# Moving the Vector engine's quantisation-constant and table setup from before the first attention group into that group

A Trainium2 kernel in raw Bass, reviewed for correctness before it was run.

## The reference

~~~python
import numpy as np
import jax
import jax.numpy as jnp
def _softmax(x, axis=-1):
    return jax.nn.softmax(x, axis=axis)
def _gelu(x):
    return jax.nn.gelu(x, approximate=True)
def _silu(x):
    return jax.nn.silu(x)
def _sigmoid(x):
    return jax.nn.sigmoid(x)
def _layernorm(x, axis=-1, eps=1e-05):
    m = jnp.mean(x, axis=axis, keepdims=True)
    v = jnp.var(x, axis=axis, keepdims=True)
    return (x - m) / jnp.sqrt(v + eps)
def _scatter_add(tgt, idx, src, axis=0):
    return tgt.at[idx].add(src)
def _segment_sum(src, seg, n):
    return jax.ops.segment_sum(src, seg, n)
kernel_name = 'mk_decoder_postln_d1_seqx_r4_370b8a'
def setup_inputs(seed: int=0):
    np.random.seed(seed)
    _w = jnp.asarray
    def _rec_inputs():
        import jax
        import jax.numpy as jnp
        _rk = jax.random.key(seed)
        x = -0.000125 + 0.9999 * jax.random.normal(jax.random.fold_in(_rk, 1), (2, 512, 1024), jnp.float32)
        _lenS = 512 - jax.random.randint(jax.random.fold_in(_rk, 7), (2,), 0, max(1, 512 // 4) + 1, jnp.int32)
        _lenS2 = 1024 - jax.random.randint(jax.random.fold_in(_rk, 8), (2,), 0, max(1, 1024 // 4) + 1, jnp.int32)
        _ctx_4096P = jax.random.normal(jax.random.fold_in(_rk, 11), (2, 16, 1024), jnp.float32)
        _ctx_4096c = jax.random.dirichlet(jax.random.fold_in(_rk, 511), 0.3 * jnp.ones((16,), jnp.float32), (2, 1024))
        _ctx_4096t = jnp.einsum('bsk,bkd->bsd', _ctx_4096c, _ctx_4096P)
        _ctx_4096t = _ctx_4096t * jax.lax.rsqrt(jnp.mean(jnp.square(_ctx_4096t)) + 1e-12) * 0.953939
        ctx_4096 = -5.72187e-05 + 0.999849 * (_ctx_4096t + 0.3 * jax.random.normal(jax.random.fold_in(_rk, 611), (2, 1024, 1024), jnp.float32))
        return (x, ctx_4096)
    x, ctx_4096 = _rec_inputs()
    def _L0_attn_setup():
        import jax, jax.numpy as jnp
        import numpy as np
        B, S, D = (2, 256, 1024)
        H, KVH, HD = (32, 8, 128)
        GROUPS = H // KVH
        LAT, LH = (256, 32)
        THETA = 10000.0
        SCALE = 1.0 / float(np.sqrt(HD))
        def _rope_cos_sin(seq_len, head_dim, theta):
            inv_freq = 1.0 / theta ** (jnp.arange(0, head_dim, 2, dtype=jnp.float32) / head_dim)
            t = jnp.arange(seq_len, dtype=jnp.float32)
            freqs = jnp.outer(t, inv_freq)
            emb = jnp.concatenate([freqs, freqs], axis=-1)
            return (jnp.cos(emb), jnp.sin(emb))
        def _rotate_half(x):
            h = x.shape[-1] // 2
            return jnp.concatenate([-x[..., h:], x[..., :h]], axis=-1)
        def _apply_rope(x, cos, sin):
            return x * cos[None, None] + _rotate_half(x) * sin[None, None]
        def _causal_attn(q, k, v, scale):
            s = jnp.einsum('bhqd,bhkd->bhqk', q, k) * scale
            mask = jnp.tril(jnp.ones((q.shape[2], k.shape[2]), dtype=bool))
            s = jnp.where(mask[None, None], s, jnp.finfo(s.dtype).min)
            p = jax.nn.softmax(s, axis=-1)
            return jnp.einsum('bhqk,bhkd->bhqd', p, v)
        key = jax.random.key(seed)
        ks = jax.random.split(key, 9)
        sd = 0.02
        mk = lambda k, shape: jax.random.normal(k, shape, dtype=jnp.float32) * sd
        return {'hidden_states': jax.random.normal(ks[0], (B, S, D), dtype=jnp.float32), 'w_q': mk(ks[1], (D, H * HD)), 'w_k': mk(ks[2], (D, KVH * HD)), 'w_v': mk(ks[3], (D, KVH * HD)), 'w_o': mk(ks[4], (H * HD, D)), 'w_lq': mk(ks[5], (D, LAT)), 'w_lk': mk(ks[6], (LAT, LH * HD)), 'w_lv': mk(ks[7], (D, LH * HD)), 'w_lo': mk(ks[8], (LH * HD, D))}
    _L0_attn_all = _L0_attn_setup()
    _L0_attn_in = {k: v for k, v in _L0_attn_all.items() if k in ('w_q', 'w_k', 'w_v', 'w_o', 'w_lq', 'w_lk', 'w_lv', 'w_lo')}
    del _L0_attn_all
    def _L0_xattn_setup():
        import jax, jax.numpy as jnp
        import numpy as np
        QMIN = 0.0
        QMAX = 255.0
        def fake_quant(x, scale, zp):
            s = scale.reshape(())
            z = zp.reshape(())
            q = jnp.clip(jnp.round(x / s + z), QMIN, QMAX)
            return (q - z) * s
        key = jax.random.key(seed)
        k1, k2 = jax.random.split(key)
        B, M, K, N = (4, 512, 1024, 1024)
        x1 = jax.random.normal(k1, (B, M, K), dtype=jnp.float32)
        x2 = jax.random.normal(k2, (B, K, N), dtype=jnp.float32)
        x1_scale = jnp.full((1,), 8.0 / 255.0, dtype=jnp.float32)
        x1_zp = jnp.full((1,), 128.0, dtype=jnp.float32)
        x2_scale = jnp.full((1,), 8.0 / 255.0, dtype=jnp.float32)
        x2_zp = jnp.full((1,), 128.0, dtype=jnp.float32)
        return {'x1': x1, 'x2': x2, 'x1_scale': x1_scale, 'x1_zp': x1_zp, 'x2_scale': x2_scale, 'x2_zp': x2_zp}
    _L0_xattn_all = _L0_xattn_setup()
    _L0_xattn_in = {k: v for k, v in _L0_xattn_all.items() if k in ('x1_scale', 'x1_zp', 'x2_scale', 'x2_zp')}
    del _L0_xattn_all
    def _L0_ffn_setup():
        import jax, jax.numpy as jnp
        import numpy as np
        FP8_MAX = 448.0
        EPS = 1e-12
        key = jax.random.key(seed)
        kx, kw = jax.random.split(key)
        x = jax.random.normal(kx, (8, 512, 1024), dtype=jnp.float32)
        weight = jax.random.normal(kw, (1024, 1024), dtype=jnp.float32) * 0.02
        return {'x': x, 'weight': weight}
    _L0_ffn_all = _L0_ffn_setup()
    _L0_ffn_in = {k: v for k, v in _L0_ffn_all.items() if k in ('weight',)}
    del _L0_ffn_all
    return {'x': x, 'ctx_4096': ctx_4096, 'L0_attn_w_q': _L0_attn_in['w_q'], 'L0_attn_w_k': _L0_attn_in['w_k'], 'L0_attn_w_v': _L0_attn_in['w_v'], 'L0_attn_w_o': _L0_attn_in['w_o'], 'L0_attn_w_lq': _L0_attn_in['w_lq'], 'L0_attn_w_lk': _L0_attn_in['w_lk'], 'L0_attn_w_lv': _L0_attn_in['w_lv'], 'L0_attn_w_lo': _L0_attn_in['w_lo'], 'L0_xattn_x1_scale': _L0_xattn_in['x1_scale'], 'L0_xattn_x1_zp': _L0_xattn_in['x1_zp'], 'L0_xattn_x2_scale': _L0_xattn_in['x2_scale'], 'L0_xattn_x2_zp': _L0_xattn_in['x2_zp'], 'L0_ffn_weight': _L0_ffn_in['weight']}
def reference(x, ctx_4096, L0_attn_w_q, L0_attn_w_k, L0_attn_w_v, L0_attn_w_o, L0_attn_w_lq, L0_attn_w_lk, L0_attn_w_lv, L0_attn_w_lo, L0_xattn_x1_scale, L0_xattn_x1_zp, L0_xattn_x2_scale, L0_xattn_x2_zp, L0_ffn_weight):
    import jax
    import jax.numpy as jnp
    def _L0_attn_ref(hidden_states, w_q, w_k, w_v, w_o, w_lq, w_lk, w_lv, w_lo):
        import jax, jax.numpy as jnp
        import numpy as np
        B, S, D = (2, 256, 1024)
        H, KVH, HD = (32, 8, 128)
        GROUPS = H // KVH
        LAT, LH = (256, 32)
        THETA = 10000.0
        SCALE = 1.0 / float(np.sqrt(HD))
        def _rope_cos_sin(seq_len, head_dim, theta):
            inv_freq = 1.0 / theta ** (jnp.arange(0, head_dim, 2, dtype=jnp.float32) / head_dim)
            t = jnp.arange(seq_len, dtype=jnp.float32)
            freqs = jnp.outer(t, inv_freq)
            emb = jnp.concatenate([freqs, freqs], axis=-1)
            return (jnp.cos(emb), jnp.sin(emb))
        def _rotate_half(x):
            h = x.shape[-1] // 2
            return jnp.concatenate([-x[..., h:], x[..., :h]], axis=-1)
        def _apply_rope(x, cos, sin):
            return x * cos[None, None] + _rotate_half(x) * sin[None, None]
        def _causal_attn(q, k, v, scale):
            s = jnp.einsum('bhqd,bhkd->bhqk', q, k) * scale
            mask = jnp.tril(jnp.ones((q.shape[2], k.shape[2]), dtype=bool))
            s = jnp.where(mask[None, None], s, jnp.finfo(s.dtype).min)
            p = jax.nn.softmax(s, axis=-1)
            return jnp.einsum('bhqk,bhkd->bhqd', p, v)
        x = hidden_states
        bsz, q_len, _ = x.shape
        q = (x @ w_q).reshape(bsz, q_len, H, HD).transpose(0, 2, 1, 3)
        k = (x @ w_k).reshape(bsz, q_len, KVH, HD).transpose(0, 2, 1, 3)
        v = (x @ w_v).reshape(bsz, q_len, KVH, HD).transpose(0, 2, 1, 3)
        lq = x @ w_lq
        lk = (lq @ w_lk).reshape(bsz, q_len, LH, HD).transpose(0, 2, 1, 3)
        lv = (x @ w_lv).reshape(bsz, q_len, LH, HD).transpose(0, 2, 1, 3)
        cos, sin = _rope_cos_sin(q_len, HD, THETA)
        q = _apply_rope(q, cos, sin)
        k = _apply_rope(k, cos, sin)
        lk = _apply_rope(lk, cos, sin)
        k = jnp.repeat(k, GROUPS, axis=1)
        v = jnp.repeat(v, GROUPS, axis=1)
        attn = _causal_attn(q, k, v, SCALE)
        lat = _causal_attn(q, lk, lv, SCALE)
        attn = attn.transpose(0, 2, 1, 3).reshape(bsz, q_len, H * HD)
        lat = lat.transpose(0, 2, 1, 3).reshape(bsz, q_len, LH * HD)
        return attn @ w_o + lat @ w_lo
    def _L0_xattn_ref(x1, x2, x1_scale, x1_zp, x2_scale, x2_zp):
        import jax, jax.numpy as jnp
        import numpy as np
        QMIN = 0.0
        QMAX = 255.0
        def fake_quant(x, scale, zp):
            s = scale.reshape(())
            z = zp.reshape(())
            q = jnp.clip(jnp.round(x / s + z), QMIN, QMAX)
            return (q - z) * s
        q1 = fake_quant(x1, x1_scale, x1_zp)
        q2 = fake_quant(x2, x2_scale, x2_zp)
        return jnp.matmul(q1, q2)
    def _L0_ffn_ref(x, weight):
        import jax, jax.numpy as jnp
        import numpy as np
        FP8_MAX = 448.0
        EPS = 1e-12
        B, S, K = x.shape
        N = weight.shape[1]
        x2 = x.reshape(-1, K)
        x_scale = FP8_MAX / jnp.maximum(jnp.max(jnp.abs(x2)), EPS)
        w_scale = FP8_MAX / jnp.maximum(jnp.max(jnp.abs(weight)), EPS)
        x_sim = jnp.clip(x2 * x_scale, -FP8_MAX, FP8_MAX)
        w_sim = jnp.clip(weight * w_scale, -FP8_MAX, FP8_MAX)
        out = x_sim @ w_sim * (1.0 / (x_scale * w_scale))
        return out.reshape(B, S, N)
    x = _layernorm(x + _L0_attn_ref(x, L0_attn_w_q, L0_attn_w_k, L0_attn_w_v, L0_attn_w_o, L0_attn_w_lq, L0_attn_w_lk, L0_attn_w_lv, L0_attn_w_lo), axis=-1)
    x = _layernorm(x + _L0_xattn_ref(x, ctx_4096, L0_xattn_x1_scale, L0_xattn_x1_zp, L0_xattn_x2_scale, L0_xattn_x2_zp), axis=-1)
    x = _layernorm(x + _L0_ffn_ref(x, L0_ffn_weight), axis=-1)
    return x
_drawn_inputs = setup_inputs
def setup_inputs(seed=0):
    import zlib
    import numpy as np
    out = dict(_drawn_inputs(seed))
    spreads = {}
    factors = {'L0_attn_w_lq': 3.773, 'L0_attn_w_lk': 3.731}
    for name, (base, spread) in spreads.items():
        noise = np.random.default_rng([zlib.crc32(name.encode()), seed]).standard_normal(out[name].shape)
        drawn = base * np.exp(spread * noise) if base else spread * noise
        out[name] = jnp.asarray(drawn.astype(out[name].dtype))
    for name, factor in factors.items():
        out[name] = (out[name] * factor).astype(out[name].dtype)
    return out
~~~

## The kernel before

This version passed the check below.

Parts that the change does not touch are left out, as marked.

~~~python
from contextlib import ExitStack
import numpy as np
import concourse.bass as bass
from concourse import mybir
ALU = mybir.AluOpType
ACT = mybir.ActivationFunctionType
F32 = mybir.dt.float32
F32R = mybir.dt.float32r
BF16 = mybir.dt.bfloat16
RMAX = bass.bass_isa.ReduceOp.max
P = 128
B, S, D = 2, 512, 1024
H, KVH, HD = 32, 8, 128
HG = H // KVH
LAT = 256
SC = 1024
FFN = 1024
KT = D // P
TT = S // P
N = 512
EPS = 1e-5
THETA = 10000.0
SCALE = 1.0 / float(np.sqrt(HD))
MASKED = -3.0e38
QMIN, QMAX = 0.0, 255.0
ROUND = 1.5 * 2.0 ** 23
FP8_MAX, ABS_EPS = 448.0, 1e-12
C_LK, C_KV, C_Q, C_LV, C_PREV, C_OWN, CHUNKS = 0, 2, 6, 14, 22, 30, 38
C_LQ = 4
C_TAIL = 8
PER_BATCH = C_LQ + KVH * CHUNKS + C_TAIL
RAW, SPLIT = 4, 6
AHEAD = 4
RAW_SLOT = [c % 4 if c < 32 else (c - 32) % 3 for c in range(CHUNKS)]
SPLIT_SLOT = [c % 6 if c < 18 else (c - 18) % 5 for c in range(CHUNKS)]
LQ_POS, TAIL_POS = 8, 0
FIRST_PARTS = [(), (), (), (), (), (8,), (), (9,), (), (10,), (), (11,), (12,), (13,), (14,), (15,)]
CROSS_PARTS = {1: (0, 0), 2: (0, 1), 3: (1, 0), 4: (1, 1)}
UNITS = 8
ROPES = 2 * HG + 1
TRI = [(3, 0, 0, 512), (2, 1, 512, 384), (0, 2, 896, 128), (1, 2, 1024, 256)]
PAIR_AT = 256
PT = [(0, 0, 0, 512), (1, 1, 512, 384), (3, 1, 896, 128), (2, 2, 1024, 256)]
SPW = 1280
PT_BANKS = [(0, 0, 512), (1, 512, 512), (2, 1024, 256)]
# ... lines 46 to 62 left out
RAW_BACK, SPLIT_BACK, RAW_USE = distances(RAW_SLOT), distances(SPLIT_SLOT), nth_use()
RAW_PER_GROUP = [RAW_SLOT.count(s) for s in range(RAW)]
# ... lines 65 to 71 left out
def program(nc, wstream, xt, x, ctxt, wf, cos, sin, mask, ident, quant, out):
    ctx = ExitStack()
    with ctx:
        def sem(name):
            return ctx.enter_context(nc.semaphore(name))
        r_dram = nc.dram_tensor("r_scratch", (2, P, TT, N), F32, kind="Internal").ap()
        q2_dram = nc.dram_tensor("q2_scratch", (2 * B * KT, P, N), BF16, kind="Internal").ap()
        wf_hi_dram, wf_lo_dram = (nc.dram_tensor(n, (2 * KT, P, N), F32, kind="Internal").ap()
                                  for n in ("wf_hi_scratch", "wf_lo_scratch"))
        NT = B * TT
        def sb(name, shape, dt, stack=ctx):
            return stack.enter_context(nc.sbuf_tensor(name, shape, dt))
# ... lines 84 to 143 left out
        BANK_A = [ctx.enter_context(nc.psum_tensor(f"bank_a{i}", [P, N], F32)) for i in range(4)]
        BANK_B = [ctx.enter_context(nc.psum_tensor(f"bank_b{i}", [P, N], F32)) for i in range(4)]
# ... lines 146 to 229 left out
        def _(sp):
# ... lines 231 to 244 left out
            def load_wf(b, g, j):
                G = g + KVH * b
# ... lines 247 to 254 left out
            def pieces(b, g, c):
                G = g + KVH * b
# ... lines 257 to 278 left out
            for c in range(C_LQ):
                load_first(sp, 2 * c)
                load(0, 0, c - C_LQ, LQ_POS + c, chunk(0, 0, c - C_LQ))
            sp.dma_start(qv[:], quant).then_inc(qv_in, 16)
            for b in range(B):
                last = KVH - 1 if b == B - 1 else KVH
                for c in range(CHUNKS):
                    load(b, 0, c, c, chunk(b, 0, c))
                    if b == 0 and c == 3:
                        for table, src in ((cos_sb, cos), (sin_sb, sin), (ident_sb, ident), (mask_sb, mask)):
                            sp.dma_start(table[:], src).then_inc(consts_in, 16)
                    if b == 0 and c == 16:
                        sp.dma_start(acc[:].rearrange("p t n -> p (t n)"), x[0]).then_inc(acc_in, 16)
# ... lines 292 to 338 left out
        def _(pool):
            def low(b, g, c, pos):
# ... lines 341 to 347 left out
                nc.gpsimd.tensor_tensor(w_lo[:, s], w_raw[:, r], w_hi[:, s].bitcast(F32),
                                        ALU.subtract).then_inc(lo_done, 1)
            def add_columns(b, G, j):
                pool.wait_ge(q2_done, 2 * G + j + 1)
                pool.wait_ge(cols_added, 2 * G + j + b + 1)
                nc.gpsimd.tensor_tensor(col_part[:, j], col_part[:, j], stage_q[:], ALU.add).then_inc(cols_added, 1)
            def piece_low(m):
                pool.wait_ge(piece_hi_done, m + 1)
                nc.gpsimd.tensor_tensor(stage_w[:].bitcast(F32R), stage_w[:], piece_hi[:].bitcast(F32),
                                        ALU.subtract).then_inc(piece_lo_done, 1)
            def add_corr(i, corr):
                pool.wait_ge(sums_added, i + 1)
                pool.wait_ge(corr_done, 2 * (i // TT) + 2)
                nc.gpsimd.tensor_tensor(acc[:, i % TT], acc[:, i % TT], corr[:], ALU.add).then_inc(corr_added, 1)
            def group(b, g, first):
                G = g + KVH * b
# ... lines 364 to 374 left out
            for b in range(B):
# ... lines 376 to 382 left out
                if b == 0:
                    pool.wait_ge(w_run_done, 2 * KVH)
                    nc.gpsimd.partition_all_reduce(col(W_ALL), col(W_RUN), P, RMAX).then_inc(w_all, 1)
                for c in range(C_TAIL):
                    low(b, KVH, c, TAIL_POS + c)
# ... lines 388 to 392 left out
        def _(act):
            def high(b, g, c, pos, n):
# ... lines 395 to 400 left out
                steps = g - n[0]
                act.wait_ge(raw_in[r], 16 * (RAW_USE[n[1]] + steps * RAW_PER_GROUP[r]))
                if SPLIT_BACK[n[1]]:
                    act.wait_ge(chunk_used, chunk(b, g, c) - SPLIT_BACK[n[1]] + 1)
# ... lines 405 to 445 left out
            def root_of_x1(b, t):
# ... lines 447 to 449 left out
                nc.scalar.activation(spread[:, n:n + 1], moments[:, n, 1:2], ACT.Sqrt,
                                     bias=col(EPS_AT)).then_inc(ln_root, 1)
            def shift_piece(G, j):
                act.wait_ge(stage_in, 16 * (2 * G + j + 1))
                act.wait_ge(scalars, 1)
                nc.scalar.activation(stage[:], stage[:], ACT.Identity, bias=qv[:, 3:4],
                                     scale=col(IS2)).then_inc(affine, 1)
            def piece_high(m):
                act.wait_ge(w_clipped, m + 1)
                wait(act, wf_out, 32 * m)
                nc.scalar.activation(piece_hi[:], stage_w[:], ACT.Copy).then_inc(piece_hi_done, 1)
            def shift_x1(i):
# ... lines 462 to 465 left out
                if i % TT >= 2:
                    act.wait_ge(q1_done, i - 1)
                nc.scalar.activation(to[:, i % 2], acc[:, i % TT], ACT.Relu, bias=qv[:, 1:2],
                                     scale=col(IS1)).then_inc(q1_shifted, 1)
            def centre_q1(i):
                of = q1f_0 if i < TT else q1f
                to = q1_0[:, i] if i < TT else q1[:, i % 2]
                act.wait_ge(q1_rounded, i + 1)
                if i >= TT + 2:
                    act.wait_ge(q1T_ready, i - 1)
                nc.scalar.activation(to, of[:, i % 2], ACT.Identity, bias=col(NRZ1),
                                     accum_out=q1_sums[:, i:i + 1]).then_inc(q1_done, 1)
            def add_sums(i):
                act.wait_ge(q1_done, i + 1)
                nc.scalar.activation(q1_shift[:, i:i + 1], q1_sums[:, i:i + 1], ACT.Copy,
                                     scale=col(C3)).then_inc(sums_scaled, 1)
                act.wait_ge(sums_scaled, i + 1)
                nc.scalar.activation(acc[:, i % TT], acc[:, i % TT], ACT.Identity,
# ... lines 484 to 523 left out
            def group(b, g, tg):
                G = g + KVH * b
                for c in range(CHUNKS):
# ... lines 527 to 556 left out
                    if c > C_PREV + 1:
# ... lines 558 to 560 left out
                        else:
                            exponentials(G, u + 2) if u + 2 < UNITS else None
                            o_high(G, u)
                        if b and not tg:
# ... lines 565 to 595 left out
            def root(i, n):
                act.wait_ge(moments_ready, n + 1)
                nc.scalar.activation(spread[:, i:i + 1], moments[:, i, 1:2], ACT.Sqrt,
                                     bias=col(EPS_AT)).then_inc(roots_ready, 1)
            def apply_layernorm(i):
                act.wait_ge(shifts_ready, i + 1)
# ... lines 602 to 671 left out
        def _(dve):
            def rotate(G, i, bank, ready):
# ... lines 674 to 676 left out
                dve.wait_ge(*ready)
                nc.vector.tensor_tensor(a, bank[:], cos_sb[:], ALU.mult)
                nc.vector.tensor_tensor(r[0:64], bank[64:128], sin_sb[64:128], ALU.mult)
                nc.vector.tensor_tensor(r[64:128], bank[0:64], sin_sb[0:64], ALU.mult).then_inc(rope_read, 1)
                dve.wait_ge(rope_read, ROPES * G + i + 1)
                nc.vector.tensor_tensor(a, a, r, ALU.add).then_inc(rope_sum, 1)
            def rotated_low(G, i, hi, lo):
                dve.wait_ge(rope_hi, ROPES * G + i + 1)
                nc.vector.tensor_tensor(lo, rope_a[i % 2], hi.bitcast(F32), ALU.subtract).then_inc(rope_lo, 1)
            def mask_scores(G, u):
                for i, (qt, bank, at, w) in enumerate(TRI):
# ... lines 688 to 690 left out
                    nc.vector.tensor_tensor_reduce(
                        out=probs[:, u % 2, at:at + w], in0=BANK_B[bank][:, col:col + w],
                        in1=mask_sb[:, N - w:N], scale=-SCALE, scalar=3.4e38, op0=ALU.add, op1=ALU.min,
                        accum_out=row_min[:, u % 2, i:i + 1]).then_inc(masked, 1)
            def normalise(G, u):
                dve.wait_ge(exped, 4 * (UNITS * G + u + 1))
                nc.vector.reciprocal(row_inv[:, u % 2], row_sum[:, u % 2]).then_inc(inverted, 1)
                dve.wait_ge(inverted, UNITS * G + u + 1)
                for i, (_, _, at, w) in enumerate(TRI):
                    part = probs[:, u % 2, at:at + w]
                    nc.vector.tensor_scalar(part, part, row_inv[:, u % 2, i:i + 1], None,
                                            ALU.mult).then_inc(normed, 1)
            def pT_low(G, u):
                for i, (bank, at, w) in enumerate(PT_BANKS):
                    dve.wait_ge(pT_hi_done, 3 * (UNITS * G + u) + i + 1)
                    nc.vector.tensor_tensor(pT_lo[:, at:at + w], BANK_B[bank][:, 0:w],
                                            pT_hi[:, at:at + w].bitcast(F32), ALU.subtract).then_inc(pT_lo_done, 1)
            def o_low(G, u):
                dve.wait_ge(o_hi_done, UNITS * G + u + 1)
                nc.vector.tensor_tensor(o_lo[:, u], BANK_B[3][:], o_hi[:, u].bitcast(F32),
                                        ALU.subtract).then_inc(o_lo_done, 1)
            def add_part(b, p, half, used, first):
                if first:
                    dve.wait_ge(acc_in, 16 * (b + 1 + (half if b else 0)))
                for t in range(TT):
                    dve.wait_ge(*bank_done(part_ready, p, t, used))
                    if not first:
                        dve.wait_ge(added, 4 * (p - 2) + t + 1)
                    where = acc[:, t, N * half:N * (half + 1)]
                    nc.vector.tensor_tensor(where, BANK_A[t][:], where, ALU.add).then_inc(added, 1)
            def quantise_piece(b, G, j):
                n = 2 * G + j
                dve.wait_ge(affine, n + 1)
                nc.vector.tensor_scalar(stage[:], stage[:], QMIN, QMAX, ALU.max, ALU.min).then_inc(piece_clipped, 1)
                dve.wait_ge(piece_clipped, n + 1)
                wait(dve, q2_out, 16 * n)
                dve.wait_ge(cols_added, n + b + 1)
                nc.vector.tensor_scalar(stage_q[:], stage[:], ROUND, col(RZ2), ALU.add,
                                        ALU.subtract).then_inc(q2_done, 1)
            def largest_weight(G, j):
                m = 2 * G + j
                dve.wait_ge(wf_in, 16 * (m + 1))
                wait(dve, w_run_done, m)
                nc.vector.tensor_reduce(col(W_PART), stage_w[:], mybir.AxisListType.X, ALU.max,
                                        apply_absolute_value=True).then_inc(w_part_done, 1)
                dve.wait_ge(w_part_done, m + 1)
                nc.vector.tensor_tensor(col(W_RUN), col(W_RUN), col(W_PART), ALU.max).then_inc(w_run_done, 1)
            def clip_weights(g, j):
                m = 2 * g + j
                dve.wait_ge(wf_in, 16 * (2 * KVH + m + 1))
                nc.vector.tensor_scalar(stage_w[:], stage_w[:], col(WS), FP8_MAX, ALU.mult, ALU.min).then_inc(w_scaled, 1)
                dve.wait_ge(w_scaled, m + 1)
                nc.vector.tensor_scalar(stage_w[:], stage_w[:], -FP8_MAX, None, ALU.max).then_inc(w_clipped, 1)
            def round_x1(i):
                at_i = (q1f_0 if i < TT else q1f)[:, i % 2]
                dve.wait_ge(q1_shifted, i + 1)
                nc.vector.tensor_scalar(at_i, at_i, QMAX, ROUND, ALU.min, ALU.add).then_inc(q1_rounded, 1)
            def cross_residual(t, half):
                n = TT * half + t
                dve.wait_ge(cross_ready, n + 1)
                dve.wait_ge(corr_added, t + 1)
                where = acc[:, t, N * half:N * (half + 1)]
                nc.vector.scalar_tensor_tensor(out=where, in0=BANK_A[t][:], scalar=col(S12), in1=where,
                                               op0=ALU.mult, op1=ALU.add).then_inc(cross_summed, 1)
            def half_stats_of_r(t, half):
                dve.wait_ge(cross_summed, TT * half + t + 1)
                nc.vector.bn_stats(stats[:, t, half], acc[:, t, N * half:N * (half + 1)]).then_inc(r_stats, 1)
            def half_stats_of_x1(b, t, half):
                n = TT * b + t
                dve.wait_ge(added, 4 * (4 * KVH * (b + 1) - 2 + half) + t + 1)
                nc.vector.bn_stats(stats[:, n, half], acc[:, t, N * half:N * (half + 1)]).then_inc(ln_stats, 1)
            def moments_of_x1(b, t):
                n = TT * b + t
                half_stats_of_x1(b, t, 1)
                dve.wait_ge(ln_stats, 2 * TT * b + TT + t + 1)
                nc.vector.bn_aggr(moments[:, n], stats[:, n].rearrange("p a n -> p (a n)")).then_inc(ln_moments, 1)
            def layernorm_of_x1(b, t):
                n = TT * b + t
                dve.wait_ge(ln_root, n + 1)
                nc.vector.reciprocal(spread[:, n:n + 1], spread[:, n:n + 1]).then_inc(ln_inv, 1)
                dve.wait_ge(ln_inv, n + 1)
                nc.vector.tensor_scalar(acc[:, t], acc[:, t], moments[:, n, 0:1], spread[:, n:n + 1],
                                        ALU.subtract, ALU.mult).then_inc(ln_done, 1)
            def weight_piece(b, g, j):
                if b == 0:
                    largest_weight(g, j)
                else:
                    clip_weights(g, j)
            def group(b, g, first):
                G = g + KVH * b
                p = 4 * KVH * b + 4 * g - 2
                tiles = [(BANK_A[h], bank_done(lk_ready, G, h, chunk(b, g, C_KV)), keys_hi[:, 1 + h], keys_lo[:, 1 + h])
                         for h in range(HG)]
                tiles += [(BANK_B[0], (kv_ready, G + 1), keys_hi[:, 0], keys_lo[:, 0])]
                tiles += [(BANK_A[h], bank_done(q_ready, G, h, chunk(b, g, C_LV)), q_hi[:, h], q_lo[:, h]) for h in range(HG)]
                for i in range(ROPES):
                    bank, ready, hi, lo = tiles[i]
                    rotate(G, i, bank, ready)
                    if i == 1 and not first:
                        o_low(G - 1, UNITS - 1)
                    if i not in (0, HG + 1):
                        rotated_low(G, i - 1, *tiles[i - 1][2:])
                    if i == HG:
                        rotated_low(G, i, hi, lo)
                        dve.wait_ge(v_hi_done, G + 1)
                        nc.vector.tensor_tensor(v_lo[:].rearrange("p t n -> p (t n)"), BANK_B[2][:],
                                                v_hi[:].bitcast(F32).rearrange("p t n -> p (t n)"),
                                                ALU.subtract).then_inc(v_lo_done, 1)
                        quantise_piece(b, G, 0)
                        if first and b:
                            dve.wait_ge(w_all, 1)
                            fp8_scale(WS, col(W_ALL))
                        weight_piece(b, g, 0)
                    if i == HG and first and b:
                        layernorm_of_x1(b - 1, 2)
                        layernorm_of_x1(b - 1, 3)
                        round_x1(0)
                        round_x1(1)
                    if i == HG + 1 and first and b:
                        round_x1(2)
                        round_x1(3)
                rotated_low(G, ROPES - 1, *tiles[-1][2:])
                for t in range(TT):
                    dve.wait_ge(lv_hi_done, TT * G + t + 1)
                    nc.vector.tensor_tensor(lv_lo[:, t], BANK_B[t][:], lv_hi[:, t].bitcast(F32),
                                            ALU.subtract).then_inc(lv_lo_done, 1)
                mask_scores(G, 0)
                normalise(G, 0)
                mask_scores(G, 1)
                quantise_piece(b, G, 1)
                for u in range(UNITS):
                    if u < 2 and first and b:
                        for t in range(TT):
                            cross_residual(t, u)
                    pT_low(G, u)
                    if u + 1 < UNITS:
                        normalise(G, u + 1)
                    if u in (0, 2) and not first:
                        add_part(b, p + u // 2, u // 2, chunk(b, g, C_PREV + 4 + 2 * u), False)
                    if u in (4, 6):
                        add_part(b, p + u // 2, u // 2 - 2, chunk(b, g, C_PREV + 4 + 2 * u), first)
                    if u + 2 < UNITS:
                        mask_scores(G, u + 2)
                    if u + 1 < UNITS:
                        o_low(G, u)
                    if u < 2 and first and b:
                        for t in range(TT):
                            half_stats_of_r(t, u)
                    if u == 1:
                        weight_piece(b, g, 1)
            def x_low(b, quarter):
                dve.wait_ge(x_hi_done, quarter + 1)
                k = slice(2 * quarter, 2 * quarter + 2)
                nc.vector.tensor_tensor(xT_lo[:, k].rearrange("p k n -> p (k n)"), x_raw[quarter % 2],
                                        xT_hi[:, k].bitcast(F32).rearrange("p k n -> p (k n)"),
                                        ALU.subtract).then_inc(x_lo_done, 1)
            steps = [0]
            def link(ins):
                steps[0] += 1
                ins.then_inc(dve_step, 1)
                dve.wait_ge(dve_step, steps[0])
            def fp8_scale(c, biggest):
                link(nc.vector.tensor_scalar(col(c), biggest, ABS_EPS, None, ALU.max))
                link(nc.vector.reciprocal(col(c), col(c)))
                link(nc.vector.tensor_scalar(col(c), col(c), FP8_MAX, None, ALU.mult))
            def correct(b, half):
                corr = corr1 if b else corr0
                dve.wait_ge(colsum_ready, 2 * b + half + 1)
                nc.vector.tensor_scalar(corr[:, N * half:N * (half + 1)], BANK_B[2 + half][:], col(C1), col(C2),
                                        ALU.mult, ALU.add).then_inc(corr_done, 1)
            def first_low(c):
                r, s = RAW_SLOT[LQ_POS + c], SPLIT_SLOT[LQ_POS + c]
                dve.wait_ge(hi_done, c + 1)
                nc.vector.tensor_tensor(w_lo[:, s], w_raw[:, r], w_hi[:, s].bitcast(F32),
                                        ALU.subtract).then_inc(lo_done, 1)
            s1, z1, s2, z2 = (qv[:, c:c + 1] for c in range(4))
            for b in range(B):
                if b == 0:
                    for k in range(KT):
                        dve.wait_ge(first_hi_done, k + 1)
                        nc.vector.tensor_tensor(xT_lo[:, k], x_first[:, k], xT_hi[:, k].bitcast(F32),
                                                ALU.subtract).then_inc(first_lo_done, 1)
                        if k % 2:
                            first_low(k // 2)
                for l in range(2):
                    dve.wait_ge(lq_hi_done, 2 * b + l + 1)
                    nc.vector.tensor_tensor(lq_lo[:, l], BANK_B[l][:], lq_hi[:, l].bitcast(F32),
                                            ALU.subtract).then_inc(lq_lo_done, 1)
                if b == 0:
                    dve.wait_ge(qv_in, 16)
                    link(nc.vector.memset(col(EPS_AT), EPS))
                    link(nc.vector.memset(col(W_RUN), 0.0))
                    link(nc.vector.reciprocal(col(IS1), s1))
                    link(nc.vector.reciprocal(col(IS2), s2))
                    for z, zc, rz, d, nd in ((z1, Z1, RZ1, D1, ND1), (z2, Z2, RZ2, D2, ND2)):
                        link(nc.vector.tensor_scalar(col(zc), z, QMIN, QMAX, ALU.max, ALU.min))
                        link(nc.vector.tensor_scalar(col(rz), col(zc), ROUND, None, ALU.add))
                        link(nc.vector.tensor_scalar(col(zc), col(rz), ROUND, None, ALU.subtract))
                        link(nc.vector.tensor_tensor(col(d), z, col(zc), ALU.subtract))
                        link(nc.vector.tensor_scalar(col(nd), col(d), -1.0, None, ALU.mult))
                    link(nc.vector.tensor_scalar(col(NRZ1), col(RZ1), -1.0, None, ALU.mult))
                    link(nc.vector.tensor_tensor(col(S12), s1, s2, ALU.mult))
                    link(nc.vector.tensor_tensor(col(KD), col(D1), col(D2), ALU.mult))
                    link(nc.vector.tensor_scalar(col(KD), col(KD), float(SC), None, ALU.mult))
                    link(nc.vector.tensor_tensor(col(C1), col(ND1), col(S12), ALU.mult))
                    link(nc.vector.tensor_tensor(col(C2), col(KD), col(S12), ALU.mult))
                    nc.vector.tensor_tensor(col(C3), col(ND2), col(S12), ALU.mult).then_inc(scalars, 1)
                    dve.wait_ge(scalars, 1)
                    dve.wait_ge(consts_in, 64)
                    link(nc.vector.memset(ones[:], 1.0))
                    nc.vector.tensor_copy(ident_b[:], ident_sb[:]).then_inc(tables, 1)
                if b:
                    correct(0, 0)
                    correct(0, 1)
                    layernorm_of_x1(0, 0)
                    layernorm_of_x1(0, 1)
                group(b, 0, True)
                with dve.Fori(1, KVH) as g:
                    group(b, g, False)
                o_low(KVH * (b + 1) - 1, UNITS - 1)
                if b + 1 < B:
                    p = 4 * KVH * (b + 1) - 2
                    add_part(b, p, 0, chunk(b, KVH, 4), False)
                    x_low(b + 1, 0)
                    x_low(b + 1, 1)
                    for t in range(TT):
                        half_stats_of_x1(b, t, 0)
                    x_low(b + 1, 2)
                    x_low(b + 1, 3)
                    add_part(b, p + 1, 1, chunk(b, KVH, 8), False)
                    for t in range(TT):
                        moments_of_x1(b, t)
            def moments_of(i, n):
                for half in range(2):
                    link(nc.vector.bn_stats(stats[:, i, half], tile(i)[:, N * half:N * (half + 1)]))
                nc.vector.bn_aggr(moments[:, i], stats[:, i].rearrange("p a n -> p (a n)")).then_inc(moments_ready, 1)
            def layernorm(i, n, done):
                dve.wait_ge(roots_ready, n + 1)
                link(nc.vector.reciprocal(spread[:, i:i + 1], spread[:, i:i + 1]))
                nc.vector.tensor_scalar(tile(i), tile(i), moments[:, i, 0:1], spread[:, i:i + 1],
                                        ALU.subtract, ALU.mult).then_inc(done, 1)
            def shift_of(i):
                dve.wait_ge(roots_ready, i + 1)
                link(nc.vector.reciprocal(spread[:, i:i + 1], spread[:, i:i + 1]))
                nc.vector.tensor_scalar(shift[:, i:i + 1], moments[:, i, 0:1], spread[:, i:i + 1], -1.0,
                                        ALU.mult, ALU.mult).then_inc(shifts_ready, 1)
            def largest_x2(i):
                dve.wait_ge(x2_done, i + 1)
                link(nc.vector.tensor_reduce(row_abs[:, i:i + 1], tile(i), mybir.AxisListType.X, ALU.max,
                                             apply_absolute_value=True))
            def x2T_low(i):
                for half in range(2):
                    dve.wait_ge(x2T_hi_done, 2 * i + half + 1)
                    part = slice(N * half, N * (half + 1))
                    nc.vector.tensor_tensor(x2T_lo[i // TT][:, i % TT, part], BANK_B[2 * (i % 2) + half][:],
                                            x2T_hi[i // TT][:, i % TT, part].bitcast(F32),
                                            ALU.subtract).then_inc(x2T_lo_done, 1)
            def late_residual(t):
                i = TT + t
                dve.wait_ge(corr_added, i + 1)
                for half in range(2):
                    dve.wait_ge(cross_ready, 2 * i + half + 1)
                    where = acc[:, t, N * half:N * (half + 1)]
                    nc.vector.scalar_tensor_tensor(out=where, in0=BANK_B[2 + half][:], scalar=col(S12), in1=where,
                                                   op0=ALU.mult, op1=ALU.add).then_inc(cross_summed, 1)
                dve.wait_ge(cross_summed, 2 * i + 2)
                moments_of(i, i)
            def finish_parked(t):
                dve.wait_ge(ffn_parked, 2 * t + 2)
                link(nc.vector.scalar_tensor_tensor(out=tile(t), in0=product_of(t), scalar=col(INV), in1=tile(t),
                                                    op0=ALU.mult, op1=ALU.add))
                moments_of(t, NT + t)
            def finish(i):
                for half in range(2):
                    dve.wait_ge(ffn_ready, 2 * i + half + 1)
                    where = tile(i)[:, N * half:N * (half + 1)]
                    nc.vector.scalar_tensor_tensor(out=where, in0=BANK_A[2 * (i % 2) + half][:], scalar=col(INV),
                                                   in1=where, op0=ALU.mult, op1=ALU.add).then_inc(ffn_read, 1)
                    dve.wait_ge(ffn_read, 2 * (i - TT) + half + 1)
                    link(nc.vector.bn_stats(stats[:, i, half], where))
                nc.vector.bn_aggr(moments[:, i], stats[:, i].rearrange("p a n -> p (a n)")).then_inc(moments_ready, 1)
            b = B - 1
# ... lines 973 to 1012 left out
            largest_x2(TT + 3)
            nc.vector.tensor_reduce(col(X_PART), row_abs[:], mybir.AxisListType.X, ALU.max).then_inc(x_max, 1)
            dve.wait_ge(x_all, 1)
            fp8_scale(XS, col(X_ALL))
            link(nc.vector.tensor_tensor(col(INV), col(XS), col(WS), ALU.mult))
            link(nc.vector.reciprocal(col(INV), col(INV)))
            link(nc.vector.tensor_tensor(col(INV), col(INV), col(XS), ALU.mult))
            finish_parked(0)
            x2T_low(TT + 1)
# ... lines 1022 to 1037 left out
            dve.wait_ge(roots_ready, NT + i + 1)
            link(nc.vector.reciprocal(spread[:, i:i + 1], spread[:, i:i + 1]))
            for half in range(2):
                where = tile(i)[:, N * half:N * (half + 1)]
                nc.vector.tensor_scalar(where, where, moments[:, i, 0:1], spread[:, i:i + 1],
                                        ALU.subtract, ALU.mult).then_inc(y_done, 1)
        @block.tensor
        def _(pe):
# ... lines 1046 to 1077 left out
            def transposes(G, u):
# ... lines 1079 to 1084 left out
                for kt, bank, at, _ in PT:
                    for qt in range(kt, TT):
                        src, dst = row[qt] + P * kt, at - N * bank + P * (qt - kt)
                        last = nc.tensor.transpose(BANK_B[bank][:, dst:dst + P], probs[:, u % 2, src:src + P],
                                                   ident_sb[:])
                    if kt != 1:
                        last.then_inc(pT_ready, 1)
# ... lines 1092 to 1121 left out
            def column_sums(b):
                pe.wait_ge(cols_added, (2 * KVH + 1) * (b + 1))
                for half in range(2):
                    nc.tensor.matmul(BANK_B[2 + half][:], ones[:], col_part[:, half], start=True,
                                     stop=True).then_inc(colsum_ready, 1)
            def transpose_q1(i):
# ... lines 1128 to 1132 left out
                for k in range(KT):
                    last = nc.tensor.transpose(bank[:].bitcast(BF16)[:, P * k:P * (k + 1)],
                                               of[:, P * k:P * (k + 1)], ident_b[:])
                last.then_inc(q1T_ready, 1)
            def early_cross(half, later):
# ... lines 1138 to 1147 left out
            def group(b, g, first):
                G = g + KVH * b
                p = 4 * KVH * b + 4 * g - 2
                for l in range(2):
                    split(b, g, C_LK + l)
                    if first:
                        pe.wait_ge(lq_lo_done, 2 * b + l + 1)
                    for h in range(HG):
                        if l == 0 and not first:
                            pe.wait_ge(added, 4 * (p - 1) + h + 1)
                        last = product(BANK_A[h][:], weights(C_LK + l, HD * h, HD * (h + 1)),
# ... lines 1159 to 1161 left out
                        elif l == 1:
                            last.then_inc(lk_ready, 1)
                if not first:
                    values(G - 1, UNITS - 1)
                if not (first and b == 0):
                    pe.wait_ge(pT_lo_done, 3 * UNITS * G)
                for c in range(4):
# ... lines 1169 to 1177 left out
                for k in range(KT):
# ... lines 1179 to 1188 left out
                    if k == 2:
                        pe.wait_ge(v_copied, G + 1)
                        if b == 0 and first:
                            pe.wait_ge(consts_in, 64)
                        if b and first:
                            pe.wait_ge(corr_done, 2)
                        for t in range(TT):
                            last = nc.tensor.transpose(BANK_B[2][:, P * t:P * (t + 1)], v_raw[:, P * t:P * (t + 1)],
                                                       ident_sb[:])
                        last.then_inc(vT_ready, 1)
                for k in range(KT):
# ... lines 1200 to 1217 left out
                def own(i):
                    if i < 4:
                        pe.wait_ge(o_lo_done, UNITS * G + i + 1)
                    free = queries_out if first else (lambda t: (added, 4 * (p + 1) + t + 1))
                    if first and b:
                        free = lambda t: (cross_summed, TT + t + 1)
                    output(b, g, C_OWN + i, C_OWN + i, i, p + 2, 0, free)
                def part(slot):
                    if first and b and slot == 0:
                        for t in range(TT):
                            pe.wait_ge(*queries_out(t))
                            transpose_q1(t)
                    if first and b and slot in CROSS_PARTS:
                        early_cross(*CROSS_PARTS[slot])
                    for i in (FIRST_PARTS[slot] if first else (slot,)):
                        prev(i) if i < 8 else own(i - 8)
                if first:
                    nc.tensor.drain().then_inc(chunk_used, C_OWN - C_PREV)
                part(0)
# ... lines 1237 to 1272 left out
            for b in range(B):
# ... lines 1274 to 1286 left out
                if b:
                    pe.wait_ge(added, 4 * 4 * KVH * b)
                    pe.wait_ge(pT_lo_done, 3 * UNITS * KVH * b)
                    pe.wait_ge(tables, 1)
                    column_sums(0)
                group(b, 0, True)
# ... lines 1293 to 1382 left out
_OUT = (B, S, D)
def kernel(x, ctx_4096, L0_attn_w_q, L0_attn_w_k, L0_attn_w_v, L0_attn_w_o, L0_attn_w_lq, L0_attn_w_lk,
# ... lines 1385 to 1424 left out
    for name, a in arrays.items():
        arrays[name] = np.ascontiguousarray(a)
        args[name] = nc.dram_tensor(name, a.shape, mybir.dt.from_np(a.dtype), kind="ExternalInput").ap()
    out = nc.dram_tensor("out", (B, TT, P, D), F32, kind="ExternalOutput").ap()
# ... lines 1429 to 1433 left out
~~~

## The change

The change shortens the start of the kernel. About two dozen tiny dependent Vector operations, which prepare the quantisation scalars, `ones` and `ident_b`, used to run between the latent-query split and the first rotary work. They become `scalar_work()`, called in the first group of batch 0 after the key rotations and before `v_lo`. The first results that need them, the quantised context piece and the running weight maximum, are computed just after that point, so the Vector engine can start on the rotary work sooner.

~~~diff
--- before.py
+++ after.py
@@ -775,8 +775,37 @@
                 if b == 0:
                     largest_weight(g, j)
                 else:
                     clip_weights(g, j)
+            steps = [0]
+            def link(ins):
+                steps[0] += 1
+                ins.then_inc(dve_step, 1)
+                dve.wait_ge(dve_step, steps[0])
+            def scalar_work():
+                s1, z1, s2, z2 = (qv[:, c:c + 1] for c in range(4))
+                dve.wait_ge(qv_in, 16)
+                link(nc.vector.memset(col(EPS_AT), EPS))
+                link(nc.vector.memset(col(W_RUN), 0.0))
+                link(nc.vector.reciprocal(col(IS1), s1))
+                link(nc.vector.reciprocal(col(IS2), s2))
+                for z, zc, rz, d, nd in ((z1, Z1, RZ1, D1, ND1), (z2, Z2, RZ2, D2, ND2)):
+                    link(nc.vector.tensor_scalar(col(zc), z, QMIN, QMAX, ALU.max, ALU.min))
+                    link(nc.vector.tensor_scalar(col(rz), col(zc), ROUND, None, ALU.add))
+                    link(nc.vector.tensor_scalar(col(zc), col(rz), ROUND, None, ALU.subtract))
+                    link(nc.vector.tensor_tensor(col(d), z, col(zc), ALU.subtract))
+                    link(nc.vector.tensor_scalar(col(nd), col(d), -1.0, None, ALU.mult))
+                link(nc.vector.tensor_scalar(col(NRZ1), col(RZ1), -1.0, None, ALU.mult))
+                link(nc.vector.tensor_tensor(col(S12), s1, s2, ALU.mult))
+                link(nc.vector.tensor_tensor(col(KD), col(D1), col(D2), ALU.mult))
+                link(nc.vector.tensor_scalar(col(KD), col(KD), float(SC), None, ALU.mult))
+                link(nc.vector.tensor_tensor(col(C1), col(ND1), col(S12), ALU.mult))
+                link(nc.vector.tensor_tensor(col(C2), col(KD), col(S12), ALU.mult))
+                nc.vector.tensor_tensor(col(C3), col(ND2), col(S12), ALU.mult).then_inc(scalars, 1)
+                dve.wait_ge(scalars, 1)
+                dve.wait_ge(consts_in, 64)
+                link(nc.vector.memset(ones[:], 1.0))
+                nc.vector.tensor_copy(ident_b[:], ident_sb[:]).then_inc(tables, 1)
             def group(b, g, first):
                 G = g + KVH * b
                 p = 4 * KVH * b + 4 * g - 2
                 tiles = [(BANK_A[h], bank_done(lk_ready, G, h, chunk(b, g, C_KV)), keys_hi[:, 1 + h], keys_lo[:, 1 + h])
@@ -791,8 +820,10 @@
                     if i not in (0, HG + 1):
                         rotated_low(G, i - 1, *tiles[i - 1][2:])
                     if i == HG:
                         rotated_low(G, i, hi, lo)
+                        if first and b == 0:
+                            scalar_work()
                         dve.wait_ge(v_hi_done, G + 1)
                         nc.vector.tensor_tensor(v_lo[:].rearrange("p t n -> p (t n)"), BANK_B[2][:],
                                                 v_hi[:].bitcast(F32).rearrange("p t n -> p (t n)"),
                                                 ALU.subtract).then_inc(v_lo_done, 1)
@@ -843,13 +874,8 @@
                 k = slice(2 * quarter, 2 * quarter + 2)
                 nc.vector.tensor_tensor(xT_lo[:, k].rearrange("p k n -> p (k n)"), x_raw[quarter % 2],
                                         xT_hi[:, k].bitcast(F32).rearrange("p k n -> p (k n)"),
                                         ALU.subtract).then_inc(x_lo_done, 1)
-            steps = [0]
-            def link(ins):
-                steps[0] += 1
-                ins.then_inc(dve_step, 1)
-                dve.wait_ge(dve_step, steps[0])
             def fp8_scale(c, biggest):
                 link(nc.vector.tensor_scalar(col(c), biggest, ABS_EPS, None, ALU.max))
                 link(nc.vector.reciprocal(col(c), col(c)))
                 link(nc.vector.tensor_scalar(col(c), col(c), FP8_MAX, None, ALU.mult))
@@ -862,9 +888,8 @@
                 r, s = RAW_SLOT[LQ_POS + c], SPLIT_SLOT[LQ_POS + c]
                 dve.wait_ge(hi_done, c + 1)
                 nc.vector.tensor_tensor(w_lo[:, s], w_raw[:, r], w_hi[:, s].bitcast(F32),
                                         ALU.subtract).then_inc(lo_done, 1)
-            s1, z1, s2, z2 = (qv[:, c:c + 1] for c in range(4))
             for b in range(B):
                 if b == 0:
                     for k in range(KT):
                         dve.wait_ge(first_hi_done, k + 1)
@@ -875,31 +900,8 @@
                 for l in range(2):
                     dve.wait_ge(lq_hi_done, 2 * b + l + 1)
                     nc.vector.tensor_tensor(lq_lo[:, l], BANK_B[l][:], lq_hi[:, l].bitcast(F32),
                                             ALU.subtract).then_inc(lq_lo_done, 1)
-                if b == 0:
-                    dve.wait_ge(qv_in, 16)
-                    link(nc.vector.memset(col(EPS_AT), EPS))
-                    link(nc.vector.memset(col(W_RUN), 0.0))
-                    link(nc.vector.reciprocal(col(IS1), s1))
-                    link(nc.vector.reciprocal(col(IS2), s2))
-                    for z, zc, rz, d, nd in ((z1, Z1, RZ1, D1, ND1), (z2, Z2, RZ2, D2, ND2)):
-                        link(nc.vector.tensor_scalar(col(zc), z, QMIN, QMAX, ALU.max, ALU.min))
-                        link(nc.vector.tensor_scalar(col(rz), col(zc), ROUND, None, ALU.add))
-                        link(nc.vector.tensor_scalar(col(zc), col(rz), ROUND, None, ALU.subtract))
-                        link(nc.vector.tensor_tensor(col(d), z, col(zc), ALU.subtract))
-                        link(nc.vector.tensor_scalar(col(nd), col(d), -1.0, None, ALU.mult))
-                    link(nc.vector.tensor_scalar(col(NRZ1), col(RZ1), -1.0, None, ALU.mult))
-                    link(nc.vector.tensor_tensor(col(S12), s1, s2, ALU.mult))
-                    link(nc.vector.tensor_tensor(col(KD), col(D1), col(D2), ALU.mult))
-                    link(nc.vector.tensor_scalar(col(KD), col(KD), float(SC), None, ALU.mult))
-                    link(nc.vector.tensor_tensor(col(C1), col(ND1), col(S12), ALU.mult))
-                    link(nc.vector.tensor_tensor(col(C2), col(KD), col(S12), ALU.mult))
-                    nc.vector.tensor_tensor(col(C3), col(ND2), col(S12), ALU.mult).then_inc(scalars, 1)
-                    dve.wait_ge(scalars, 1)
-                    dve.wait_ge(consts_in, 64)
-                    link(nc.vector.memset(ones[:], 1.0))
-                    nc.vector.tensor_copy(ident_b[:], ident_sb[:]).then_inc(tables, 1)
                 if b:
                     correct(0, 0)
                     correct(0, 1)
                     layernorm_of_x1(0, 0)
~~~

## The check

The check is the build for the chip, then a run in the instruction-level simulator with its race detector on. The run must end, and the outputs must be finite and agree with the reference within bounds. The ways it can end:

A. it passes
B. a data race: two accesses to the same memory (SBUF, PSUM or DRAM) that nothing orders, a PSUM bank conflict among them
C. a semaphore race: a wait that different increments can meet, or an increment or clear that is not ordered with a wait and can change what the wait sees
D. deadlock or hang: instructions wait on each other for ever, whether the build finds the cycle, the simulator stops, or the run times out
E. NaN or inf turns up in an output or on the way
F. wrong values: finite, but they differ from the reference by more than the check allows
G. a read of memory that was never written or still holds another tile's data, or an access out of bounds
H. the build refuses the kernel: no space, an operand or instruction that the hardware rules do not allow, or a check of the builder such as low-precision accumulation
I. the chip stops the program with an error

## The review, before the run

**What moved.** The block carried two DMA waits on the Vector queue, `dve.wait_ge(qv_in, 16)` and `dve.wait_ge(consts_in, 64)`. They used to precede `group(0, 0, True)`. They now run at `i == HG`, after `rotate` for i = 0..4 and the `rotated_low` calls for those tiles.

**Least trusted place: `cos_sb` and `sin_sb` in `rotate`.**
- SP writes both tables: `sp.dma_start(table[:], src).then_inc(consts_in, 16)`. Four tables give 64.
- `rotate` reads them with `nc.vector.tensor_tensor(a, bank[:], cos_sb[:], ALU.mult)` and the two `sin_sb` halves.
- In the old order the block's `consts_in` wait stood before every rotation, so it covered `cos_sb`, `sin_sb` and `mask_sb` as well as `ident_sb`.
- In the new order rotations 0 to 4 of the first group come before it.

The shown wait in `rotate` is `dve.wait_ge(*ready)`. For i = 0 that is `lk_ready` from the PE. The latent keys need LQ and chunks `C_LK` and `C_LK + 1`. SP issues those loads before the tables, which follow chunk 3.

The PE's own `pe.wait_ge(consts_in, 64)` is at `k == 2` of a later loop, after the `lk_ready` increments. It therefore passes no order to rotations 0 to 3.

The Trainium skill's page "DMA: Bandwidth & Descriptors" says only the full completion count shows that data has landed, and that placing DMAs on the same queue is not a substitute for waiting on it. No visible chain joins the table DMAs to these reads.

The tables probably land in time. They are issued once LQ chunk 3 has freed its raw slot. The first rotation still needs the rest of LQ, its split and most of the latent-key matmuls. Finite, correct values are likely, but a race detector objects to the missing order itself. Three lines of `rotate` are hidden. They most likely name `a` and `r` and guard reuse of the rope buffers. A table wait there would have been redundant before.

**Checked and found safe.**
- `mask_sb`: `mask_scores` comes after `scalar_work` in Vector order.
- `ident_sb` and `ident_b`: the copy follows the wait. `column_sums` runs in batch 1 after `pe.wait_ge(tables, 1)`.
- `W_RUN`: its memset is linked before `weight_piece(b, g, 0)`, the first `largest_weight`.
- `RZ2`: written before `quantise_piece(b, G, 0)`, which follows `v_lo`.
- `IS2` on ACT: `shift_piece` still waits `scalars >= 1`. `IS1`, `NRZ1`, `C3` and `EPS_AT` are used later.
- `dve_step`: `steps` counts in trace order. `scalar_work` runs once, and the other group call to `link`, through `fp8_scale`, is only for `first and b`. No loop trip repeats a threshold.
- `scalars` and `tables` are each still raised once.
- Names: `fp8_scale` is a closure resolved when called. `s1..z2` became local, and no shown later line needs them.
- Arithmetic, shapes and dtypes are unchanged.

**Deadlock.** `scalars` is now raised after rotated keys 0 to 4 are split, which needs `rope_hi` from ACT. If ACT ran `shift_piece(0, 0)` before its fifth rope split, ACT would wait for `scalars` while DVE waited for `rope_hi`. The ACT order is hidden. Placing the block before the `v_hi_done` wait also covers a `shift_piece` that comes before the value split. Apart from its own Vector increments, `scalar_work` itself waits only on DMAs, and SP can issue the tables because `first_low(3)` is already done. Some risk remains.

**Uninitialised read.** If the tables were late in simulated time, the same hole would show as a read of unwritten SBUF. The timing above makes that less likely than the race report.

Chances: A 0.11, B 0.74, C 0.01, D 0.06, E 0.01, F 0.01, G 0.04, H 0.01, I 0.01.

Forecast: B

## The result

The version failed with a data race.

~~~text
RaceCondition: Single-core race (core 0)
READ(cos_sb) without proper synchronization with prior op WRITE(cos_sb) that updates consts_in to 16, but this READ only waited on consts_in >= 0. The prior op is SDMA packets on HWDGE queue of SP (qSPDynamicHW) engines 0,1,2,3,4,5,6,7,8,9,10,11,12,13,14,15 (#14 on engine 0).
Prior Instruction I-71 :  SP DMACopy out=[dt.float32@cos_sb_set:[[512, 128], [1, 512]]] in=[dt.float32@cos_set:[[512, 128], [1, 512]]] queue=qSPDynamicHW mode=Copy oob_is_err=True cce_op=AluOpType.bypass single_packet=False ant_dge_precooked=True  update:S[consts_in]+=16
Current Instruction I-4020 : DVE TensorTensor wait:S[lk_ready]>=1 out=[dt.float32@probs_set:[[2560, 128], [1, 512]]] in=[dt.float32@bank_a0_set:[[512, 128], [1, 512]], dt.float32@cos_sb_set:[[512, 128], [1, 512]]] op=AluOpType.mult 
~~~

## The repair

A later version passed the same check. Against the failing version:

~~~diff
--- before.py
+++ after.py
@@ -796,19 +796,18 @@
                     link(nc.vector.tensor_scalar(col(nd), col(d), -1.0, None, ALU.mult))
                 link(nc.vector.tensor_scalar(col(NRZ1), col(RZ1), -1.0, None, ALU.mult))
                 link(nc.vector.tensor_tensor(col(S12), s1, s2, ALU.mult))
                 link(nc.vector.tensor_tensor(col(KD), col(D1), col(D2), ALU.mult))
                 link(nc.vector.tensor_scalar(col(KD), col(KD), float(SC), None, ALU.mult))
                 link(nc.vector.tensor_tensor(col(C1), col(ND1), col(S12), ALU.mult))
                 link(nc.vector.tensor_tensor(col(C2), col(KD), col(S12), ALU.mult))
                 nc.vector.tensor_tensor(col(C3), col(ND2), col(S12), ALU.mult).then_inc(scalars, 1)
                 dve.wait_ge(scalars, 1)
-                dve.wait_ge(consts_in, 64)
                 link(nc.vector.memset(ones[:], 1.0))
                 nc.vector.tensor_copy(ident_b[:], ident_sb[:]).then_inc(tables, 1)
             def group(b, g, first):
                 G = g + KVH * b
                 p = 4 * KVH * b + 4 * g - 2
                 tiles = [(BANK_A[h], bank_done(lk_ready, G, h, chunk(b, g, C_KV)), keys_hi[:, 1 + h], keys_lo[:, 1 + h])
                          for h in range(HG)]
                 tiles += [(BANK_B[0], (kv_ready, G + 1), keys_hi[:, 0], keys_lo[:, 0])]
                 tiles += [(BANK_A[h], bank_done(q_ready, G, h, chunk(b, g, C_LV)), q_hi[:, h], q_lo[:, h]) for h in range(HG)]
@@ -895,18 +894,20 @@
                         dve.wait_ge(first_hi_done, k + 1)
                         nc.vector.tensor_tensor(xT_lo[:, k], x_first[:, k], xT_hi[:, k].bitcast(F32),
                                                 ALU.subtract).then_inc(first_lo_done, 1)
                         if k % 2:
                             first_low(k // 2)
                 for l in range(2):
                     dve.wait_ge(lq_hi_done, 2 * b + l + 1)
                     nc.vector.tensor_tensor(lq_lo[:, l], BANK_B[l][:], lq_hi[:, l].bitcast(F32),
                                             ALU.subtract).then_inc(lq_lo_done, 1)
+                if b == 0:
+                    dve.wait_ge(consts_in, 64)
                 if b:
                     correct(0, 0)
                     correct(0, 1)
                     layernorm_of_x1(0, 0)
                     layernorm_of_x1(0, 1)
                 group(b, 0, True)
                 with dve.Fori(1, KVH) as g:
                     group(b, g, False)
                 o_low(KVH * (b + 1) - 1, UNITS - 1)
~~~

## Which parts matter

Each of these was run through the same check:

- only the part of the repair at lines 805 to 805 (from `dve.wait_ge(consts_in, 64)`) of the failing version: failed with a data race, as before
- only the part of the repair at lines 904 to 904 (from `if b:`) of the failing version: passed the check

## Why

The cause is the place of one wait. SP loads four tables with `sp.dma_start(table[:], src).then_inc(consts_in, 16)`, in the order `cos_sb`, `sin_sb`, `ident_sb`, `mask_sb`, so all four have landed at 4 × 16 = 64.

Before the change, the block under `if b == 0:` held `dve.wait_ge(consts_in, 64)` and stood ahead of `group(b, 0, True)`. The nearest visible use was `nc.vector.tensor_copy(ident_b[:], ident_sb[:])`. Through Vector program order the same wait also covered every later Vector read of the tables, the `cos_sb` and `sin_sb` reads in `rotate` among them.

The change carried the wait into `scalar_work()`, called at `if i == HG:`. In that trip `rotate(G, i, bank, ready)` comes first. With `HG` = 4, rotations 0 to 4 of the first group therefore precede the wait.

The message fits this:
- The writer is the SP copy into `cos_sb` that "updates consts_in to 16", the first of the four increments.
- The reader is a Vector multiply with inputs `bank_a0_set` and `cos_sb_set` and `wait:S[lk_ready]>=1`. That is `nc.vector.tensor_tensor(a, bank[:], cos_sb[:], ALU.mult)` for `BANK_A[0]`, the i = 0 tile at G = 0.
- `lk_ready` comes from PE latent-key products. In the visible code the PE's own `pe.wait_ge(consts_in, 64)` comes later in its group, at `k == 2`, so `lk_ready` at 1 says nothing of the tables. The tool puts the known order at "consts_in >= 0".

The `sin_sb` reads that follow in `rotate` have the same gap. The tool named only `cos_sb`.

The repair has two parts. The part at line 904 puts `if b == 0:` and `dve.wait_ge(consts_in, 64)` just before the first group. It passed the check alone, so it is the whole remedy. It is a cure: the Vector engine waits for the full count of the four table transfers before any rotation starts.

The part at line 805 deletes the wait inside `scalar_work()`. Alone it failed with a data race as before. With the line 904 wait in place the deleted wait is redundant, because the same engine has already seen 64 and no further increment of `consts_in` is shown. The deletion is tidying.

The pass with line 904 alone also shows that, with the scalar chain inside the group, the check finds no race and no deadlock once the table wait comes before the rotations.

The evidence does not settle whether the tables had in fact landed when the read ran. The report concerns missing order, and no output values are shown.

## On a chip

Possibly. By the Trainium skill's page "DMA: Bandwidth & Descriptors", only the full semaphore count shows that a transfer has landed, so on a chip the first rotations could multiply by stale `cos_sb` or `sin_sb` bytes and give wrong keys with no error. SP issues the tables just after chunk 3, and the first rotation still waits for latent-key products, so they would probably arrive in time; no timing and no chip run is shown.

## The review in hindsight

The review named the fault and the letter. The deciding step was to ask what else the moved wait had covered: "it covered `cos_sb`, `sin_sb` and `mask_sb` as well as `ident_sb`", followed by "rotations 0 to 4 of the first group come before it".

It then closed one way out by checking that the PE's wait on `consts_in` at `k == 2` lies after the `lk_ready` increments. The tool's reader, a `BANK_A[0]` multiply waiting on `lk_ready` at 1, is the i = 0 rotation it pointed to.

It also kept likely timing apart from order, which is why it chose B over wrong values or an unwritten read. The doubt it left about `scalars` and a deadlock is removed by the run of the line 904 part, in which the scalar chain stays at its new place and the check passes.

## What to carry to other kernels

When a block that contains a semaphore wait is moved later, list every later instruction on that engine that reads or writes data the semaphore guards, not only those in the block, and any on other engines that take their order from this engine. A wait serves all that follows it in program order, so readers that end up ahead of it lose the ordering it gave them. If the work should move but the readers stay, leave the wait where it was. A DMA issued long before its reader is not ordered by that alone: wait for the full count on a path to that reader.
